# A change to a kernel

A Trainium2 kernel in raw Bass. Each change is traced through the code before it is run; then its result is given, and at the end why.

## The inputs

From the reference program:

~~~python
kernel_name = 'mk_gnn_preln_d2_gnn_r16_b816f7'
~~~

The reference program's inputs, by name, type and shape:

~~~text
x: float32 [6250, 128]
src: int32 [206250]
dst: int32 [206250]
L0_gnn_W_enc: float32 [128, 128]
L0_gnn_b_enc: float32 [128]
L0_gnn_msg_W1: float32 [2, 128, 256]
L0_gnn_msg_b1: float32 [2, 128]
L0_gnn_msg_W2: float32 [2, 128, 128]
L0_gnn_msg_b2: float32 [2, 128]
L0_gnn_upd_W: float32 [2, 128, 256]
L0_gnn_upd_b: float32 [2, 128]
L0_gnn_ln_g: float32 [2, 128]
L0_gnn_ln_b: float32 [2, 128]
L0_gnn_W_out: float32 [128, 128]
L0_gnn_b_out: float32 [128]
L1_gnn_Wl: float32 [3, 128, 128]
L1_gnn_bl: float32 [3, 128]
L1_gnn_Wr: float32 [3, 128, 128]
~~~

## The kernel

This version passes the check below. Parts that the changes do not touch are left out, as marked.

~~~python
from contextlib import ExitStack
import concourse.bass as bass
from concourse import mybir
F32 = mybir.dt.float32
BF16 = mybir.dt.bfloat16
I32 = mybir.dt.int32
F32R = mybir.dt.float32r
ALU = mybir.AluOpType
ACT = mybir.ActivationFunctionType
AX = mybir.AxisListType.X
N = 6250
E = 206250
D = 128
P = 125
NT = N // P
# ... lines 16 to 23 left out
CELL = 128
# ... lines 25 to 38 left out
RK = 10
COLS = RG * RK
BOTH = 2 * COLS
SORTS = NT // 2
FORE = RK // 2
WIN = 128 * RK
GW = 32
# ... lines 46 to 51 left out
SLOT = [0, 1, 2, 0, 1, 2, 3]
CELL_RING = 4
LEAD = 8
PAY = 30
# ... lines 56 to 61 stand in the diff
ENC, MSG, UPD_H, UPD_M, OUT, LIN_L, LIN_R = 0, 1, 5, 7, 9, 10, 13
NW = 16
CONSTANTS = 31
B_1, B_UPD, B_OUT, B_LIN = 0, 2, 4, 5
# ... lines 66 to 70 left out
PB = 5
STAGE0 = {name: PB + NT * k for k, name in enumerate(STAGES)}
TB = 10
# ... lines 74 to 78 left out
class Steps:
    def __init__(self, eng, sem):
        self.eng, self.sem, self.base, self.k, self.i, self.per = eng, sem, 0, 0, None, 0
    def now(self):
        return self.base + self.k if self.i is None else self.i * self.per + (self.base + self.k)
    def did(self, ins):
        ins.then_inc(self.sem, 1)
        self.k += 1
        return self.now()
    def after(self, value):
        self.eng.wait_ge(self.sem, value)
    def last(self):
        self.after(self.now())
    def enter(self, i, per):
        self.base, self.k, self.i, self.per = self.base + self.k, 0, i, per
    def leave(self, times):
        assert self.k == self.per, (self.k, self.per)
        self.base, self.k, self.i = self.base + times * self.per, 0, None
def build(nc, x, src, dst, W_enc, b_enc, msg_W1, msg_b1, msg_W2, msg_b2, upd_W, upd_b, ln_g, ln_b,
          W_out, b_out, Wl, bl, Wr, out):
    with ExitStack() as ctx:
        def sb(name, shape, dt=F32):
            return ctx.enter_context(nc.sbuf_tensor(name, shape, dt))
        def sem(name):
            return ctx.enter_context(nc.semaphore(name))
# ... lines 104 to 112 left out
        H = Hs[:, 1:NT + 1, :]
# ... lines 114 to 122 left out
        TAB = tabf[0:P, :].bitcast(BF16).rearrange("p (n t c d) -> p n t c d", n=2, t=NT, c=PARTS)
# ... lines 124 to 127 left out
        X = tabf[0:P, NT * 2 * D:NT * 3 * D].rearrange("p (t d) -> p t d", d=D)
# ... lines 129 to 137 left out
        before = sb("before", [P, P])
# ... lines 139 to 173 left out
        arena = sb("arena", [128, arena_words])
# ... lines 175 to 181 left out
            def carve(shape, dt=F32):
                n = 1
                for k in shape[1:]:
                    n *= k
                size = (n + 1) // 2 if dt == BF16 else n
                a = memory[0:shape[0], at[0]:at[0] + size]
                at[0] += size
                assert at[0] <= words, (at[0], words)
                if dt != F32:
                    a = a.bitcast(dt)[:, 0:n]
                dims = " ".join(f"d{k}" for k in range(1, len(shape)))
                return a.rearrange(f"p ({dims}) -> p {dims}", **{f"d{k}": shape[k] for k in range(1, len(shape))})
            return carve
        carve = carver(arena, arena_words)
# ... lines 196 to 200 left out
        carve = carver(arena, STAGE_WORDS)
# ... lines 202 to 206 left out
        carve = carver(arena, arena_words)
# ... lines 208 to 222 left out
        carve = carver(arena, arena_words)
# ... lines 224 to 230 left out
        carve = carver(arena[:, STAGE_WORDS:], arena_words - STAGE_WORDS)
# ... lines 232 to 234 left out
        carve = carver(tabf[:, half:2 * half], half)
        slist[1][1] = carve([128, 2, 4 * RG * CELL], BF16)
        stack_in = [carve([96, RG, D], BF16) for _ in range(2)]
        carve = carver(arena, arena_words)
# ... lines 239 to 242 left out
        carve = carver(Hf, NT * D)
        one_cell = carve([128, 2, COLS, NT], BF16)
        payload = carve([128, BOTH, PAY], BF16)
        one_slot1 = carve([128, COLS, CELL], BF16)
        carve = carver(AGGf, NT * W)
        one_slot0 = carve([128, COLS, CELL], BF16)
        ranks_bf = carve([128, 2, RG, RK * NT], BF16)
        prod = carve([128, COLS, NT], BF16)
        extra4 = carve([128, NT, RG, 2])
        one_slot = [one_slot0, one_slot1]
        carve = carver(tabf[:, (NW + L0) * D:half], half - (NW + L0) * D)
        from_slots = carve([128, RG, NT, KS], BF16)
        ovint = carve([128, RG, NT], I32)
        carve = carver(Hf, NT * D)
        dstl = carve([P, ET], I32)
        samp = carve([P, NT])
        carve = carver(AGGf, NT * W)
        less = carve([P, NT, RG * (NT + 2)], BF16)
        carve = carver(arena, arena_words)
        win = carve([128, 2, BOTH], I32)
        node = carve([128, 2, BOTH])
# ... lines 264 to 270 stand in the diff
        off2 = carve([128, 2, BOTH, 2], BF16)
        to2 = carve([128, 2, BOTH, 2], BF16)
        q1 = carve([128, BOTH, 2], BF16)
        rank = carve([128, BOTH])
        selfe = carve([128, 2, BOTH])
        others = carve([128, 2, BOTH])
        selfto = carve([128, 2, BOTH])
        quot = carve([128, 2, 3, BOTH])
        first = carve([128, 2, 3, BOTH])
        keep = carve([128, BOTH])
        code = carve([128, BOTH])
        code2 = carve([128, BOTH, 2], BF16)
        one_k = carve([128, BOTH, KW], BF16)
        placing = carve([128, BOTH])
        slot0 = carve([128, BOTH])
        over = carve([128, BOTH], BF16)
        otot = carve([128, 2 * RG], BF16)
        oslot = carve([128, BOTH])
        slot1 = carve([128, BOTH, 2], BF16)
# ... lines 290 to 306 left out
        psCell, psOver = bank[4:8], bank[7][:, 256:256 + BOTH]
# ... lines 308 to 380 left out
        o_s = sem("sort_source_tiles_ready")
        o_kj = sem("sort_slot_starts_ready")
        o_pool = sem("sort_gpsimd_step")
        o_ov = sem("sort_overflow_marked")
# ... lines 385 to 388 left out
        o_perm = sem("sort_slots_filled")
        o_S = sem("sort_slots_copied")
        o_turn = sem("sort_slots_turned")
# ... lines 392 to 397 stand in the diff
        f_table = sem("cells_source_rows_stored")
        f_list = [[sem(f"cells_slot_list_loaded{w}_{n}") for n in range(2)] for w in range(2)]
        f_cur = [sem(f"cells_tile_rows_copied{n}") for n in range(2)]
# ... lines 401 to 435 left out
        def hold(eng, name, s, value):
            eng.wait_ge(s, value)
            eng.sem_inc(gate[name], 1)
# ... lines 439 to 474 left out
        def twice(a):
            return a.rearrange("p (t o) -> p t o", o=1).to_broadcast([128, BOTH, 2])
        def sort_sp(sp, load_weights):
            def windows(at):
                for u in range(2):
                    for g in range(RG):
                        start = sp.value_load(loi[0:1, at(g, u)], min_val=0, max_val=E - WIN)
                        c = u * COLS + g * RK
# ... lines 483 to 485 left out
            windows(lambda g, u: slice(g * (NT + 2) + u, g * (NT + 2) + u + 1))
            load_weights()
            with sp.Fori(0, SORTS - 1) as i:
# ... lines 489 to 497 left out
        def sort_pool(pool, prepare_weights):
            step = Steps(pool, o_pool)
            def starts(m, v):
                hold(pool, "pool", o_s, m + 1)
                q = [quot[:, v, k, :] for k in range(3)]
                f = [first[:, v, k, :] for k in range(3)]
                a = step.did(pool.tensor_scalar(q[0], s_of[:, v], 0.25, -0.375, ALU.mult, ALU.add))
# ... lines 505 to 523 stand in the diff
                pe.wait_ge(o_less, c + 1)
                for t in range(c * TB, (c + 1) * TB):
                    m = pe.matmul(psCount[0:1, 0:RG * (NT + 2)], ones_bf[0:P, 0:1], less[:, t, :], start=t == 0, stop=t == NT - 1)
            m.then_inc(o_nless, 1)
# ... lines 528 to 550 left out
            def overflow(m):
                pe.wait_ge(o_ov, m + 1)
                at = psOver.rearrange("p (g k) -> p g k", k=RK)
                beyond = over.rearrange("p (g k) -> p g k", k=RK)
                pe.matmul(at, below_bf[:], otot.rearrange("p (g o) -> p g o", o=1).to_broadcast([128, 2 * RG, RK]), start=True, stop=False)
                for k in range(RK - 1):
# ... lines 557 to 564 stand in the diff
                    g = t // RK
                    m = pe.matmul(psSlot[:, g * PAY:(g + 1) * PAY], one_slot[u][:, t, :], payload[:, u * COLS + t, :], start=t == 0, stop=t == COLS - 1,
                                  skip_group_check=True)
                m.then_inc(o_perm, 1)
# ... lines 569 to 580 left out
            ranks(1, 1)
            pe.wait_ge(o_totc, 2)
            pe.wait_ge(o_rkc, 4)
            prepare_weights()
# ... lines 585 to 598 stand in the diff
                    turn(i * 2 + (k + 1))
# ... lines 600 to 611 stand in the diff
                m = pe.matmul(psCount[0:1, 480:481], ones[:, 0:1], placed[:, n:n + 1], start=n == 0, stop=n == 1)
            m.then_inc(o_nless, 1)
        def sort_act(act, prepare_weights):
            def totals(n, u, starting=False):
# ... lines 616 to 625 left out
            def store(m, v, at, tiles, stored):
# ... lines 627 to 630 left out
                act.copy(XT[:, tiles, :], psTurn[:, 256:512].rearrange("k (w p) -> k w p", w=2)[:, :, 0:P]).then_inc(o_ST, 1)
# ... lines 632 to 634 left out
            def keep_slots(n, u, tile, turned):
                if turned is not None:
                    hold(act, "act", o_turn, turned)
                hold(act, "act", o_perm, n + 1)
                act.copy(to_slots[:, :, tile, :], view[:, :, KW:KW + KS].rearrange("p g (o k) -> p g o k", o=1))
                act.copy(from_slots[:, :, tile, :], view[:, :, 0:KS].rearrange("p g (o k) -> p g o k", o=1))
                act.copy(extra4[:, tile, :, :], view[:, :, 2 * KW:PAY].rearrange("p (o g) e -> p o g e", o=1))
                act.copy(Sb[:, u], view[:, :, 0:2 * KW].rearrange("p g (a k) -> p a k g", a=2)[:, :, 0:KS, :]).then_inc(o_S, 1)
# ... lines 643 to 651 left out
            for m in range(2):
# ... lines 653 to 655 left out
                if m:
                    store(0, 0, slice(1, 3), slice(0, 2), None)
                for u in range(2):
                    keep_slots(2 * m + u, u, slice(2 * m + u, 2 * m + u + 1), 1 if m else None)
                act.wait_ge(s_h, 1)
                normalise(lambda w: slice(2 * m + w, 2 * m + w + 1))
            with act.Fori(0, SORTS // 2 - 1) as i:
# ... lines 663 to 671 left out
            m = SORTS - 1
            store(m - 1, 1, slice(2 * m - 1, 2 * m + 1), slice(2 * m - 2, 2 * m), 16 * (SORTS // 2))
            for u in range(2):
                keep_slots(2 * m + u, u, slice(2 * m + u, 2 * m + u + 1), m)
            normalise(lambda w: slice(2 * m + w, 2 * m + w + 1))
            store(m, 0, slice(2 * m + 1, 2 * m + 3), slice(2 * m, 2 * m + 2), 16 * (SORTS // 2))
            for u in range(2):
                act.wait_ge(o_store[u], 16 * (SORTS // 2 + 1))
        def sort_dve(dve, input_step):
# ... lines 681 to 685 left out
            for c in range(NB_LOOPS):
                at = slice(c * TB, (c + 1) * TB)
                dve.tensor_tensor(less[:, at, :], samp[:, at].rearrange("p (t o) -> p t o", o=1).to_broadcast(grid),
                                  starts_at[0:P].rearrange("p g t -> p (g t)").rearrange("p (o e) -> p o e", o=1).to_broadcast(grid), ALU.is_lt
                                  ).then_inc(o_less, 1)
            dve.wait_ge(o_nless, 1)
# ... lines 692 to 699 stand in the diff
                fr, to = node[:, 0, :], node[:, 1, :]
                t = [scale[:, k, :] for k in range(2)]
# ... lines 702 to 708 stand in the diff
                b = step.did(dve.tensor_tensor(to2[:, v], twice(local), twice(group0), ALU.subtract))
                step.after(a)
# ... lines 711 to 728 stand in the diff
                    step.last()
                if not starting:
                    dve.wait_ge(o_rank, n * 2 - 2)
                dve.tensor_tensor(pairs(one_cell[:, u]), columns(col1, NT, COLS), along(q1[:, u * COLS:(u + 1) * COLS], NT), ALU.is_equal
                                  ).then_inc(o_cell, 1)
            def pick_ranks(n, u):
                dve.wait_ge(o_rkc, n * 2 + 2)
                a = step.did(dve.tensor_tensor(pairs(prod), pairs(one_cell[:, u]),
                                               pairs(ranks_bf[:, u].rearrange("p g (k c) -> p (g k) c", c=NT)), ALU.mult))
                step.after(a)
# ... lines 739 to 751 stand in the diff
                with nc.allow_low_precision(reason="a count of at most ten"):
                    dve.tensor_reduce(otot, over.rearrange("p (g k) -> p g k", k=RK), AX, ALU.add).then_inc(o_ov, 1)
                step.after(b)
                b = step.did(dve.tensor_tensor(slot0, placing, keep, ALU.mult))
                step.after(c)
                c = step.did(dve.scalar_tensor_tensor(out=code2, in0=twice(over), scalar=float(KS), in1=twice(code), op0=ALU.mult, op1=ALU.add))
                step.after(b)
                step.did(dve.tensor_tensor(slot0, slot0, selfto[:, v], ALU.add))
                step.after(c)
# ... lines 761 to 768 stand in the diff
            def find_slots(m, starting=False):
                dve.wait_ge(o_ovr, m + 1)
                a = step.did(dve.scalar_tensor_tensor(out=oslot, in0=psOver, scalar=float(SPARE_J * GW + 1), in1=over, op0=ALU.add, op1=ALU.mult))
                step.after(a)
                a = step.did(dve.tensor_tensor(slot1, twice(slot0), twice(oslot), ALU.add))
                step.after(a)
                for u in range(2):
                    if not starting:
                        dve.wait_ge(o_perm, m * 2 + (u - 1))
                    dve.tensor_tensor(pairs(one_slot[u]), columns(col1, CELL, COLS), along(slot1[:, u * COLS:(u + 1) * COLS], CELL), ALU.is_equal
                                      ).then_inc(o_slot, 1)
# ... lines 780 to 793 stand in the diff
            for t in range(NT):
                input_step.did(dve.bn_stats(stats[:, t, :], X[:, t, :]))
            input_variance_dve(dve, input_step)
            sort_pair(0, 0, 0, True, slice(2, 4))
            dve.wait_ge(s_std, 1)
            a = input_step.did(dve.reciprocal(rstd[:], std[:]))
            input_step.after(a)
# ... lines 801 to 807 stand in the diff
            sort_pair(SORTS - 1, NT - 2, 0, False, None)
            dve.wait_ge(o_S, NT)
            spare = slice(SPARE_J * GW, (SPARE_J + 1) * GW)
            step.did(dve.tensor_scalar(filled, to_slots[:, :, 0:NT].rearrange("p g t k -> p g (t k)"), 0.0, None, ALU.is_gt))
            step.did(dve.tensor_reduce(selfs[:, 1:NT + 1], extra4[:, :, :, 0], AX, ALU.add))
            step.did(dve.scalar_tensor_tensor(out=ovf[spare], in0=extra4[spare, :, :, 1].rearrange("p t g -> p g t"), scalar=float(P),
                                              in1=from_slots[spare, :, :, SPARE], op0=ALU.mult, op1=ALU.add))
            step.last()
            step.did(dve.tensor_scalar(ovint[spare], ovf[spare], -1.0, 0.0, ALU.add, ALU.max))
            step.did(dve.tensor_reduce(placed[:, 1:2], selfs[:, 1:NT + 1], AX, ALU.add))
            step.last()
            dve.sem_inc(o_flag, 1)
            dve.tensor_reduce(placed[:, 0:1], filled.rearrange("p g e -> p (g e)"), AX, ALU.add).then_inc(o_flag, 1)
            dve.wait_ge(o_nless, 2)
            step.did(dve.tensor_scalar(missing[:, 0:1], psCount[0:1, 480:481], -1.0, float(E), ALU.mult, ALU.add))
# ... lines 823 to 854 left out
        def cells_sp(sp, l):
# ... lines 856 to 865 left out
            for u in range(2):
                sp.wait_ge(o_store[u], 16 * (SORTS // 2 + 1))
            for half in range(2):
                lists(2 * l, 0, half, slice(1, 2), visit_base(2 * l) + ahead(2 * l, 3))
            for c in range(NB_LOOPS):
# ... lines 871 to 875 left out
                if c == 2:
                    sp.wait_ge(f_stack[0], 128 * (l + 1))
                    stack(0, slice(0, 1), 1 + tiles_before(2 * l, False))
            sp.wait_ge(f_stack[1], 128 * (l + 1))
            for h in range(2):
# ... lines 881 to 887 left out
                def pair(i):
# ... lines 889 to 895 left out
                if h:
                    sp.wait_ge(f_toN, visit_done(NT - 1, kk - 1, 2, 3))
                    with sp.Fori(0, NT // 2 - 1) as i:
                        pair(i)
                else:
                    with sp.Fori(0, TB * (NB_LOOPS - 1) // 2 - 1) as i:
                        pair(i)
                    sp.wait_ge(f_stack[2], 64 * (l + 1))
                    with sp.Fori(TB * (NB_LOOPS - 1) // 2 - 1, NT // 2 - 1) as i:
                        pair(i)
                for half in range(2):
                    lists(kk, 1, half, slice(NT, NT + 1), visit_done(NT - 3, kk, part_end(kk, half), 3))
                    if half == 0:
                        stack(1, slice(NT - 1, NT), 1 + tiles_before(kk, False) + NT - 2)
                if h == 0:
                    rows_of_pair(slice(NT - 2, NT))
                    for half in range(2):
                        lists(kk + 1, 0, half, slice(1, 2), visit_done(NT - 2, kk, part_end(kk, half), 3))
                        if half == 0:
                            stack(0, slice(0, 1), 1 + tiles_before(kk, False) + NT - 1)
                else:
                    lists(kk, 0, 0, slice(NT, NT + 1), visit_done(NT - 2, kk, 2, 3))
        def cells_pool(pool, l):
# ... lines 919 to 932 left out
            def far_rows(t):
                tile = slice(t, t + 1) if isinstance(t, int) else bass.ds(t, 1)
# ... lines 935 to 938 left out
            own_slots(2 * l, slice(0, 1), 0, visit_base(2 * l) + ahead(2 * l, 1))
            own_rows(0, 0, 16 * (l * NT + 1), visit_base(2 * l) + ahead(2 * l, 2))
            for h in range(2):
# ... lines 942 to 945 left out
                def visit(i, w, to_next):
# ... lines 947 to 951 left out
                    if to_next:
                        next_kk = kk + 1 if h == 0 else kk
                        own_slots(next_kk, slice(0, 1) if h == 0 else slice(NT, NT + 1), 0, free)
                        own_rows(0, 0, None if h else 16 * ((kk + 1) * (NT // 2) + 1), used)
                        return
                    tile = slice(i * 2 + w + 1, i * 2 + w + 2) if isinstance(i, int) else bass.ds(i * 2 + (w + 1), 1)
                    own_slots(kk, tile, 1 - w, free)
                    own_rows(0, 1 - w, i * 16 + 16 * (kk * (NT // 2) + 1 + w), used)
                with pool.Fori(0, NT // 2 - 1) as i:
# ... lines 961 to 964 left out
        def cells_pe(pe, l):
            for h in range(2):
                kk = 2 * l + h
                n, ks = VISIT[h], HALVES[h]
                def gather(i, pos):
# ... lines 970 to 978 left out
                    for g in range(RG):
                        for p in range(PARTS):
                            for j in range(RG):
                                q = j * GW
                                s = 4 * k + j
                                if s < NT:
                                    fr, rows = toN[:, b, g * CELL + q:g * CELL + q + GW], TAB[:, 0, s, p, :]
                                elif j == SPARE_J:
                                    fr, rows = ident_bf[:, g * GW:(g + 1) * GW], ovrows[:, p, :]
                                else:
                                    continue
                                pe.matmul(psCell[b][q:q + GW, g * D:(g + 1) * D], fr, rows, start=g == 0 and p == 0, stop=False,
# ... lines 991 to 1012 left out
                with pe.Fori(0, NT) as i:
# ... lines 1014 to 1016 left out
        def cells_act(act, l):
            for h in range(2):
                kk = 2 * l + h
                act.wait_ge(f_sca, visit_base(kk))
                with act.Fori(0, NT) as i:
# ... lines 1022 to 1026 left out
        def cells_dve(dve, l):
            for h in range(2):
                kk = 2 * l + h
                n = VISIT[h]
                def by_node(i, w, pos):
# ... lines 1032 to 1038 left out
                    span = slice(c, c + RG * CELL)
                    dve.tensor_scalar(toN[:, SLOT[at]], slist[v][half][0:P, 0, span], row1[0:P, :], None, ALU.is_equal)
                    dve.tensor_scalar(toB[:, SLOT[at]], slist[v][half][0:96, 1, span], row32[:], None, ALU.is_equal).then_inc(f_toN, 1)
                def by_slot(i, w, pos):
# ... lines 1043 to 1046 left out
                    dve.tensor_tensor(toE[:, SLOT[at]], col1[:, 0:GW].rearrange("p (o e) -> p o e", o=1).to_broadcast([128, RG, GW]),
                                      curS[:, tile % 2, at, :].rearrange("p (g o) -> p g o", o=1).to_broadcast([128, RG, GW]),
                                      ALU.is_equal).then_inc(f_toE, 1)
# ... lines 1050 to 1061 left out
                with dve.Fori(0, NT // 2) as i:
# ... lines 1063 to 1070 left out
                sums(1, slice(NT, NT + 1), visit_done(NT - 1, kk, n - 1), (kk + 1) * NT + 1)
            dve.wait_ge(f_add[1], 1 + 2 * (l + 1) * (NT + 1))
            dve.wait_ge(f_add[0], 1 + 2 * (l + 1) * NT)
            dve.sem_inc(s_agg, 1)
        def kept_chunk(i, l, c):
            return i * (UNITS // 2) + ((l - 1) * PAIRED * (UNITS // 2) + c)
        def linear_sp(sp, l):
            if l == 0:
                with sp.Fori(0, PAIRED) as i:
# ... lines 1080 to 1086 left out
            with sp.Fori(0, PAIRED) as i:
# ... lines 1088 to 1099 left out
        def linear_pool(pool, l):
# ... lines 1101 to 1113 left out
            if l == 0:
# ... lines 1115 to 1121 left out
                own_slots(slice(0, 1), 0)
            hold(pool, "pool", h_rows, 32 * NB_LOOPS * (l + 1))
            with pool.Fori(0, PAIRED) as i:
# ... lines 1125 to 1134 left out
        def linear_pe(pe, l):
# ... lines 1136 to 1172 left out
            if l:
                pe.wait_ge(s_tab, (l + 1) * NB_LOOPS)
                with pe.Fori(0, PAIRED) as i:
# ... lines 1176 to 1180 left out
            with pe.Fori(0, PAIRED) as i:
# ... lines 1182 to 1184 left out
        def linear_act(act, l):
            if l:
                with act.Fori(0, PAIRED) as i:
# ... lines 1188 to 1191 left out
            with act.Fori(0, PAIRED) as i:
# ... lines 1193 to 1198 left out
        def counts_dve(dve, l):
            def onehots(i, pos):
# ... lines 1201 to 1204 left out
                for a, numbers in enumerate((col1, colg)):
                    o = dve.tensor_tensor(pairs(oneE[:, pos % RING, :, a, :]), columns(numbers, 126, GROUP),
                                          along(curS2[:, pos * GROUP:(pos + 1) * GROUP, a, :], 126), ALU.is_equal)
                o.then_inc(l_from, 1)
            def far_onehots(i, u):
                hold(dve, "dve", l_ovd[u], i + (l * PAIRED + 1))
                dve.tensor_scalar(ovone[:, u, :], colg[:], ovto[:, bass.ds(i * 2 + u, 1)], None, ALU.is_equal).then_inc(l_ovo[u], 1)
            def sums(i, at, u, pos):
                hold(dve, "dve", l_sum, group_done(i, l, pos))
                add = add_parts(i, l, u)
                dve.scalar_tensor_tensor(out=AGGs[:, at, 0:D], in0=Hs[:, at, :], scalar=selfs[0:P, at], in1=part_sums(u, 2, D),
                                         op0=ALU.mult, op1=ALU.add).then_inc(l_add, 1)
# ... lines 1217 to 1220 left out
            def sums_kept(i, at, u, q):
                hold(dve, "dve", l_unit, i * UNITS + ((l - 1) * PAIRED * UNITS + q + 1 + UNIT_RING))
                dve.scalar_tensor_tensor(out=AGGs[:, at, 0:D], in0=Hs[:, at, :], scalar=selfs[0:P, at], in1=part_sums(u, 1, D),
                                         op0=ALU.mult, op1=ALU.add).then_inc(l_add, 1)
                hold(dve, "dve", l_add, i * 2 + (4 * PAIRED + 2 + (l - 1) * (NT + 1) + (1 if u == 0 else 0) + 1))
                dve.tensor_tensor(AGGs[:, at, 0:D], AGGs[:, at, 0:D], part_sums(u, 0, D), ALU.add).then_inc(l_agg, 1)
            if l:
                with dve.Fori(0, PAIRED) as i:
# ... lines 1229 to 1236 left out
                sums_kept(PAIRED, slice(NT, NT + 1), 1, -1)
                dve.wait_ge(l_agg, 2 + (NT + 1) * (l + 1))
                dve.sem_inc(s_agg, 1)
                return
            dve.wait_ge(l_clear, 3)
            with dve.Fori(0, PAIRED) as i:
# ... lines 1243 to 1253 left out
            sums(PAIRED, slice(NT, NT + 1), 1, -1)
            dve.wait_ge(l_agg, 2 + (NT + 1) * (l + 1))
            dve.sem_inc(s_agg, 1)
        def general_sp(sp, k):
# ... lines 1258 to 1276 left out
            for u, to in enumerate((AGG, AGG1)):
                sp.dma_start(to, sums_dram[u][0:N, :].rearrange("(t p) d -> p t d", p=P)).then_inc(g_back, 16)
        def staged(name):
            return STAGE0[name] + 2 * STAGES.index(name)
        def stage_pool(pool, name, ready, value):
# ... lines 1282 to 1284 left out
            with pool.Fori(0, NB_LOOPS) as i:
# ... lines 1286 to 1289 left out
            pool.sem_inc(s_in, 2)
        def general_pool(pool, k):
# ... lines 1292 to 1300 left out
            with pool.Fori(0, PAIRS) as i:
# ... lines 1302 to 1321 left out
        def stage_pe(pe, name, products):
# ... lines 1323 to 1339 left out
            with pe.Fori(0, NB_LOOPS) as i:
# ... lines 1341 to 1344 left out
            pe.sem_inc(s_tT, 1)
        def general_pe(pe, k):
            done = 2 * PAIRS * k + 2
            with pe.Fori(0, PAIRS) as i:
# ... lines 1349 to 1360 left out
        def stage_act(act, name):
# ... lines 1362 to 1364 left out
            with act.Fori(0, NB_LOOPS) as i:
# ... lines 1366 to 1375 left out
            act.sem_inc(s_agg_in, 1)
        def general_act(act, k):
            done = 2 * PAIRS * k + 2
            with act.Fori(0, PAIRS) as i:
# ... lines 1380 to 1383 left out
        def input_variance_dve(dve, step):
# ... lines 1385 to 1387 left out
            b = step.did(dve.tensor_tensor(sq[:], even[:, :, 1], odd[:, :, 1], ALU.subtract))
            c = step.did(dve.tensor_tensor(var[:], even[:, :, 2], odd[:, :, 2], ALU.add))
            step.after(c)
            d = step.did(dve.tensor_scalar(mean[:], mean[:], 0.5, None, ALU.mult))
            e = step.did(dve.tensor_tensor(sq[:], sq[:], sq[:], ALU.mult))
            f = step.did(dve.tensor_scalar(var[:], var[:], 1.0 / D, None, ALU.mult))
            step.after(f)
            dve.scalar_tensor_tensor(out=var[:], in0=sq[:], scalar=0.25, in1=var[:], op0=ALU.mult, op1=ALU.add
                                     ).then_inc(s_var, 1)
        def duo(q):
            return slice(2 * q, 2 * q + 2)
        def block_of(c):
            return slice(c * TB, (c + 1) * TB)
# ... lines 1401 to 1403 left out
        def update_pe(pe, l, q):
            pe.wait_ge(m_aTc, l * DUOS + q + 1)
            reused(pe, m_zs, l * DUOS + q - 1)
            for w in range(2):
                to = psZ[q % 2][0:P, w * D:(w + 1) * D]
                pe.matmul(to, HT[:, 2 * q + w, :], wT[:, UPD_H + l, :], start=True, stop=False)
                m = pe.matmul(to, aT[:, q % 2, w, 0:P], wM[:, l, :], start=False, stop=True)
# ... lines 1411 to 1433 left out
        def first_pe(pe):
            pe.wait_ge(o_ST, SORTS)
# ... lines 1436 to 1537 left out
        def statistics_dve(dve, step, c, value):
# ... lines 1539 to 1541 left out
            a = step.did(dve.tensor_tensor(sq[:, at], even[:, :, 1], odd[:, :, 1], ALU.subtract))
            b = step.did(dve.tensor_tensor(var[:, at], even[:, :, 2], odd[:, :, 2], ALU.add))
            step.did(dve.tensor_tensor(mean[:, at], even[:, :, 1], odd[:, :, 1], ALU.add))
            step.after(a)
            a = step.did(dve.tensor_tensor(sq[:, at], sq[:, at], sq[:, at], ALU.mult))
            step.after(a)
            dve.scalar_tensor_tensor(out=var[:, at], in0=sq[:, at], scalar=D / 4.0, in1=var[:, at], op0=ALU.mult, op1=ALU.add).then_inc(s_var, 1)
        def scale_dve(dve, step, c, n):
# ... lines 1550 to 1552 left out
            step.after(a)
            dve.scalar_tensor_tensor(out=shift[:, at], in0=mean[:, at], scalar=-0.5, in1=rstd[:, at], op0=ALU.mult, op1=ALU.mult).then_inc(m_rs, 1)
        def split_dve(dve, l, p):
# ... lines 1556 to 1566 left out
            if 0 <= p - SPLIT < DUOS:
# ... lines 1568 to 1571 left out
                dve.tensor_tensor(rests[:, q % 3].rearrange("p t n d -> p n t d"), raws[:, q % 3].rearrange("p t n d -> p n t d"),
                                  TAB[:, :, duo(q), 0, :], ALU.subtract).then_inc(m_rest, 1)
# ... lines 1574 to 1578 left out
        def between_dve(dve, step, l):
            last = l + 1 == L0
            if l == 0:
# ... lines 1582 to 1586 left out
                step.after(a)
# ... lines 1588 to 1627 left out
        def rest_block_dve(dve, c):
            at = block_of(c)
            dve.wait_ge(m_hi, L0 * DUOS + c + 1)
            dve.tensor_tensor(AGG[:, at, 0:D], H[:, at, :], TAB[:, 0, at, 0, :], ALU.subtract).then_inc(m_rest, 1)
        def low_block_dve(dve, c):
# ... lines 1633 to 1635 left out
            dve.tensor_tensor(TAB[:, 0, at, 2, :], AGG[:, at, 0:D], TAB[:, 0, at, 1, :], ALU.subtract).then_inc(s_tab, 1)
        def low_pool(pool, l, q):
            hold(pool, "pool", m_mid, l * DUOS + q + 1)
            pool.tensor_tensor(TAB[:, :, duo(q), 2, :], rests[:, q % 3].rearrange("p t n d -> p n t d"), TAB[:, :, duo(q), 1, :], ALU.subtract
                               ).then_inc(m_low, 1)
        def first_pool(pool):
            hold(pool, "pool", o_ST, SORTS)
# ... lines 1643 to 1646 left out
        def between_pool(pool, l):
            last = l + 1 == L0
            def bias_rows(q):
                if l * DUOS + q - 2 > 0:
                    hold(pool, "pool", m_zs, l * DUOS + q - 2)
                for w in range(2):
                    o = pool.tensor_scalar(spread[:, q % 3, w, :], b2upd[:, l, :], degc[:, 2 * q + w:2 * q + w + 1], None, ALU.mult)
# ... lines 1654 to 1673 left out
        def linear_dve(dve, step, l):
            base, last = STAGE0[f"lin{l}"], l == L1 - 1
            with dve.Fori(0, NB_LOOPS) as i:
                step.enter(i, (3 if last else 2) * TB)
                now = {}
                for t in range(TB + 3):
                    if t >= 3:
                        dve.wait_ge(s_dve, now[t - 3, 1])
                        dve.sem_inc(s_tE, 1)
# ... lines 1683 to 1685 left out
                    if 1 <= t <= TB:
                        r = t - 1
                        to = raw[:, r % PB, 0:1, :] if last else H[:, bass.ds(i * TB + r, 1), :]
                        hold(dve, "dve", s_dve, now[r, 0])
                        now[r, 1] = step.did(dve.scalar_tensor_tensor(
                            out=to, in0=psO[r % PB][0:P, 0:D].rearrange("p (o d) -> p o d", o=1), scalar=invdeg[:, bass.ds(i * TB + r, 1)],
# ... lines 1692 to 1699 left out
            if last:
                dve.sem_inc(s_fin, 1)
# ... lines 1702 to 1711 left out
        def table_dve(dve, step, l):
            step.last()
            for c in range(NB_LOOPS + 1):
# ... lines 1715 to 1717 left out
                if c >= 1:
# ... lines 1719 to 1721 left out
                    dve.tensor_tensor(TABR[:, at, 1, :], H[:, at, :], TABR[:, at, 0, :].bitcast(F32), ALU.subtract).then_inc(s_tab, 1)
        def general_dve(dve, step, k):
            tables = 2 if k < L0 else 1
            done = 2 * PAIRS * k + 2
            with dve.Fori(0, PAIRS) as i:
# ... lines 1727 to 1732 left out
                for u in range(2):
                    dve.wait_ge(g_dve, now[u])
                    dve.tensor_scalar(drep[:, u, :], ones[0:P, 0:P], dcol[:, u:u + 1], None, ALU.mult).then_inc(g_drep, 1)
                for u in range(2):
                    dve.wait_ge(g_dT, i * 2 + (u - 1 + done))
                    dve.tensor_scalar(same[:, u, :], psD[u][0:P, 0:P], dcol[:, u:u + 1], None, ALU.is_equal).then_inc(g_same, 1)
# ... lines 1739 to 1746 left out
                for u in range(2):
                    dve.wait_ge(g_dve, now[u])
                    dve.wait_ge(g_add[k // 2][u], i * 16 + added(k))
                    dve.scalar_tensor_tensor(out=widx[:, u:u + 1], in0=wsel[:, u, 1:2], scalar=wsel[:, u, 0:1],
                                             in1=dcol[:, u:u + 1], op0=ALU.mult, op1=ALU.add).then_inc(g_widx, 1)
# ... lines 1752 to 1773 left out
        def _(sp):
            sp.dma_start(dstl, dst.rearrange("(p t) -> p t", p=P)).then_inc(o_dst, 16)
            for fr, to in rows_of_x(x, X):
                sp.dma_start(to, fr).then_inc(s_x, 16)
# ... lines 1778 to 1793 left out
            def load_weights():
                for to, fr in loads:
                    sp.dma_start(to, fr).then_inc(s_w, 16)
# ... lines 1797 to 1806 left out
            for fr, to in rows_of_x(x, X):
                sp.dma_start(to, fr).then_inc(s_x, 16)
# ... lines 1809 to 1814 left out
            for to, fr in rows_of_x(out, X):
                sp.dma_start(to, fr).then_inc(s_out, 16)
            sp.wait_ge(s_out, 32)
        @block.gpsimd
        def _(pool):
# ... lines 1820 to 1837 left out
            for g in range(RG):
                pool.tensor_scalar(starts_at[:, g, :], tilei[:, 0, :], float(g * GW), None, ALU.add).then_inc(s_pset, 1)
# ... lines 1840 to 1849 left out
            pool.sem_inc(s_const, 1)
            for empty in (s_in, s_tT, s_tC, s_tO, s_tE):
                pool.sem_inc(empty, PB)
            for empty in (g_msg, g_widx, g_same, g_cp, g_sum, l_agg):
                pool.sem_inc(empty, 2)
            for empty in (l_from, l_C, l_Cc, l_sum):
                pool.sem_inc(empty, BODY)
            for empty in (f_toN, f_toE, f_gat, f_msg, f_sca):
                pool.sem_inc(empty, LEAD)
            for empty in f_add + l_ovd + f_cur[1:]:
                pool.sem_inc(empty, 1)
            pool.sem_inc(o_store[1], 16)
            for stored in l_keep:
                pool.sem_inc(stored, 16)
            for widened in l_cast:
                pool.sem_inc(widened, KEPT_BUFFERS)
            pool.sem_inc(l_unit, UNIT_RING)
            pool.memset(to_slots[:, :, NT, :], 0.0)
            pool.memset(selfs[:, 0:1], 0.0)
            def prepare_weights():
                hold(pool, "pool", s_w, 16 * LOADS)
                for l, c in enumerate([C_B2 + l for l in range(L0)] + [C_ENC]):
                    pool.tensor_scalar(b2rep[:, l, :], ones[:, 0:P], cols[:, c:c + 1], None, ALU.mult).then_inc(s_b2, 1)
# ... lines 1873 to 1990 left out
~~~

## The check

Each version is built for the chip and then run in the instruction-level simulator with its race detector on. The run must end, and the outputs must be finite and agree with the reference within bounds. A version can fail by a data race, a semaphore race, a deadlock, NaN or inf, wrong values, a read of memory that it has not written, or a refusal by the build. The simulator fills memory that was never written with NaN and refuses most reads of bytes that still belong to an earlier tile. The race detector takes semaphore waits and drains, with what follows from them, as order. Queue order serves between TensorE's matmuls and transposes, except in the row-tile case below; on another engine it does not order a compute instruction's write after an earlier compute instruction's read, whatever the distance. It also counts as data races, when nothing orders them, two engines on one PSUM bank and 32-partition quadrant, reads included; two matmuls from different row tiles of one tiling mode into one bank and quadrant; and two Pool instructions in which different Q7 cores both read or both write the same 16 partitions, the cores being counted from each operand's start partition. A wait on an engine's compute instruction covers its earlier compute instructions. Most reads of SBUF or PSUM bytes last written under another tensor's name are refused, padding included.

## Change 1, to the kernel above

~~~diff
--- before.py
+++ after.py
@@ -56,6 +56,7 @@
 KW = 14
 TURNED = 2 * KS * RG
 FOLD = NT // 4 * 2
+FOLD2 = (NT - FOLD) // 4 * 2
 MAGIC = 1.5 * 2.0 ** 23
 assert ET % SAMPLE == 0 and BODY % RING == 0 and 4 * FULL + 2 == NT and KS == FULL + 1
 assert NT * P == N and ET * P == E and NT % 2 == 0 and ET % 2 == 0
@@ -264,7 +265,8 @@
         s_of = carve([128, 2, BOTH])
         scale = carve([128, 2, BOTH])
         local = carve([128, BOTH])
-        loops = carve([128, BOTH])
+        differ = carve([128, BOTH])
+        minus = carve([128, BOTH])
         inside = carve([128, 2, BOTH])
         group0 = carve([128, BOTH])
         group1 = carve([128, BOTH])
@@ -392,6 +394,7 @@
         o_ST = sem("sort_turned_copied")
         o_store = [sem(f"sort_slots_stored{u}") for u in range(2)]
         o_dve = sem("sort_vector_step")
+        o_pay = sem("sort_loop_and_overflow_payload_ready")
         o_flag = sem("sort_overflow_fill_and_flag_ready")
         f_stack = [sem(f"cells_stack_stored{c}") for c in range(3)]
         f_stk = [sem(f"cells_tile_rows_loaded{w}") for w in range(2)]
@@ -505,19 +508,37 @@
                 step.did(pool.tensor_scalar(f[0], s_of[:, v], float(GW), 1.0, ALU.mult, ALU.add))
                 hold(pool, "pool", o_pool, a)
                 a = step.did(pool.tensor_scalar(q[1], q[0], MAGIC, None, ALU.add))
+                step.did(pool.tensor_tensor(selfe[:, v], inside[:, 1, :], others[:, v], ALU.subtract))
                 hold(pool, "pool", o_pool, a)
                 a = step.did(pool.tensor_scalar(q[2], q[1], MAGIC, None, ALU.subtract))
+                step.did(pool.tensor_scalar(minus, s_of[:, v], -float(P), None, ALU.mult))
                 hold(pool, "pool", o_pool, a)
                 a = step.did(pool.tensor_scalar(f[1], q[2], float(4 * GW), None, ALU.mult))
+                step.did(pool.tensor_tensor(selfto[:, v], selfe[:, v], local, ALU.mult))
                 hold(pool, "pool", o_pool, a)
-                pool.tensor_tensor(f[2], f[0], f[1], ALU.subtract).then_inc(o_kj, 1)
+                a = step.did(pool.tensor_tensor(f[2], f[0], f[1], ALU.subtract))
+                hold(pool, "pool", o_pool, a)
+                pool.tensor_tensor(off2[:, v], twice(minus), twice(node[:, 0, :]), ALU.add).then_inc(o_kj, 1)
+            def payload_ends(m, v, starting=False):
+                if not starting:
+                    hold(pool, "pool", o_perm, m * 2)
+                a = step.did(pool.tensor_copy(payload[:, :, 2 * KW], selfe[:, v]))
+                hold(pool, "pool", o_ov, m + 1)
+                hold(pool, "pool", o_pool, a)
+                pool.tensor_tensor(payload[:, :, 2 * KW + 1], over, s_of[:, v], ALU.mult).then_inc(o_pay, 1)
             starts(0, 0)
             prepare_weights()
-            with pool.Fori(0, SORTS // 2) as i:
-                step.enter(i, 2 * 5)
+            starts(1, 1)
+            payload_ends(0, 0, True)
+            with pool.Fori(0, SORTS // 2 - 1) as i:
+                step.enter(i, 2 * (9 + 1))
                 for k in range(2):
-                    starts(i * 2 + (k + 1), 1 - k)
-                step.leave(SORTS // 2)
+                    starts(i * 2 + (k + 2), k)
+                    payload_ends(i * 2 + (k + 1), 1 - k)
+                step.leave(SORTS // 2 - 1)
+            starts(SORTS - 1, 0)
+            payload_ends(SORTS - 2, 1)
+            payload_ends(SORTS - 1, 0)
         def sort_pe(pe, prepare_weights):
             pe.wait_ge(s_const, 1)
             for c in range(NB_LOOPS):
@@ -557,8 +578,10 @@
                     o = pe.matmul(at[:, :, k + 1:RK], ident_bf[:], beyond[:, :, k:k + 1].to_broadcast([128, 2 * RG, RK - 1 - k]),
                                   start=False, stop=k == RK - 2)
                 o.then_inc(o_ovr, 1)
-            def fill(n, u, starting=False):
+            def fill(n, u, pair, starting=False):
                 pe.wait_ge(o_slot, n + 1)
+                if u == 0:
+                    pe.wait_ge(o_pay, pair + 1)
                 if not starting:
                     pe.wait_ge(o_S, n)
                 for t in range(COLS):
@@ -585,14 +608,14 @@
             overflow(0)
             for u in range(2):
                 ranks(2 + u, u)
-            fill(0, 0, True)
-            fill(1, 1)
+            fill(0, 0, 0, True)
+            fill(1, 1, 0)
             overflow(1)
             turn(0, True)
             for u in range(2):
                 ranks(4 + u, u)
             for u in range(2):
-                fill(2 + u, u)
+                fill(2 + u, u, 1)
             with pe.Fori(0, SORTS // 2 - 1) as i:
                 for k in range(2):
                     overflow(i * 2 + (k + 2))
@@ -600,12 +623,12 @@
                     for u in range(2):
                         ranks(i * 4 + (2 * k + u + 6), u)
                     for u in range(2):
-                        fill(i * 4 + (2 * k + u + 4), u)
+                        fill(i * 4 + (2 * k + u + 4), u, i * 2 + (k + 2))
             m = SORTS - 1
             overflow(m)
             turn(m - 1)
             for u in range(2):
-                fill(2 * m + u, u)
+                fill(2 * m + u, u, m)
             turn(m)
             pe.wait_ge(o_flag, 2)
             for n in range(2):
@@ -692,8 +715,12 @@
             step.did(dve.tensor_scalar(lo[:], psCount[0:1, 0:RG * (NT + 2)], float(SAMPLE), float(1 - SAMPLE), ALU.mult, ALU.add))
             step.last()
             dve.tensor_scalar(loi[:], lo[:], 0.0, float(E - WIN), ALU.max, ALU.min).then_inc(o_lo, 1)
-            def find_cells(m, v, tiles):
+            def find_cells(m, v, tiles, level):
                 dve.wait_ge(o_win, m * (4 * RG * 16) + 4 * RG * 16)
+                if level:
+                    dve.wait_ge(o_kj, m)
+                if level > 1:
+                    dve.wait_ge(o_pay, m - 1)
                 a = step.did(dve.tensor_scalar(node, win, 1.0, None, ALU.add))
                 step.after(a)
                 dve.sem_inc(o_read, 1)
@@ -702,7 +729,7 @@
                 a = step.did(dve.tensor_scalar(t[0], fr, 1.0 / P, -((P + 1) / 2) / P, ALU.mult, ALU.add))
                 b = step.did(dve.tensor_tensor(local.rearrange("p (u c) -> p u c", u=2), to.rearrange("p (u c) -> p u c", u=2),
                                                tilec[:, 0, tiles].rearrange("p (u o) -> p u o", o=1).to_broadcast([128, 2, COLS]), ALU.subtract))
-                step.did(dve.tensor_tensor(loops, fr, to, ALU.is_equal))
+                step.did(dve.tensor_tensor(differ, fr, to, ALU.not_equal))
                 step.after(a)
                 a = step.did(dve.tensor_scalar(t[1], t[0], MAGIC, None, ALU.add))
                 step.after(b)
@@ -711,18 +738,13 @@
                 a = step.did(dve.tensor_scalar(s_of[:, v], t[1], MAGIC, None, ALU.subtract))
                 step.after(b)
                 b = step.did(dve.tensor_tensor(inside[:, 0, :], to2[:, v, :, 0], group1, ALU.is_le))
-                step.after(a)
-                dve.sem_inc(o_s, 1)
-                step.did(dve.scalar_tensor_tensor(out=off2[:, v], in0=twice(s_of[:, v]), scalar=-float(P), in1=twice(fr), op0=ALU.mult, op1=ALU.add))
                 step.after(b)
                 b = step.did(dve.scalar_tensor_tensor(out=inside[:, 1, :], in0=to2[:, v, :, 0], scalar=1.0, in1=inside[:, 0, :],
                                                       op0=ALU.is_ge, op1=ALU.mult))
                 step.after(b)
-                b = step.did(dve.tensor_tensor(selfe[:, v], loops, inside[:, 1, :], ALU.mult))
+                b = step.did(dve.tensor_tensor(others[:, v], inside[:, 1, :], differ, ALU.mult))
                 step.after(b)
-                b = step.did(dve.tensor_tensor(others[:, v], inside[:, 1, :], selfe[:, v], ALU.subtract))
-                step.did(dve.tensor_tensor(selfto[:, v], selfe[:, v], local, ALU.mult))
-                step.after(b)
+                dve.sem_inc(o_s, 1)
                 step.did(dve.scalar_tensor_tensor(out=q1, in0=twice(s_of[:, v]), scalar=1.0, in1=twice(others[:, v]), op0=ALU.add, op1=ALU.mult))
             def mark_cells(n, u, starting=False):
                 if u == 0:
@@ -739,13 +761,17 @@
                 dve.sem_inc(o_prod, 1)
                 a = step.did(dve.tensor_tensor(prod[:, :, 0:FOLD], prod[:, :, 0:FOLD], prod[:, :, NT - FOLD:NT], ALU.add))
                 step.after(a)
-                a = step.did(dve.tensor_reduce(rank[:, u * COLS:(u + 1) * COLS], prod[:, :, 0:NT - FOLD], AX, ALU.add))
+                a = step.did(dve.tensor_tensor(prod[:, :, 0:FOLD2], prod[:, :, 0:FOLD2], prod[:, :, NT - FOLD - FOLD2:NT - FOLD], ALU.add))
+                step.after(a)
+                a = step.did(dve.tensor_reduce(rank[:, u * COLS:(u + 1) * COLS], prod[:, :, 0:NT - FOLD - FOLD2], AX, ALU.add))
                 step.after(a)
             def place(m, v, starting=False):
                 a = step.did(dve.scalar_tensor_tensor(out=keep, in0=rank, scalar=float(GW), in1=others[:, v], op0=ALU.is_lt, op1=ALU.mult))
                 dve.wait_ge(o_kj, m + 1)
                 b = step.did(dve.tensor_tensor(placing, rank, first[:, v, 2, :], ALU.add))
                 step.after(a)
+                if not starting:
+                    dve.wait_ge(o_pay, m)
                 a = step.did(dve.tensor_tensor(over, others[:, v], keep, ALU.subtract))
                 c = step.did(dve.scalar_tensor_tensor(out=code, in0=quot[:, v, 2, :], scalar=1.0, in1=keep, op0=ALU.add, op1=ALU.mult))
                 step.after(a)
@@ -761,8 +787,6 @@
                 c = step.did(dve.tensor_tensor(pairs(one_k), columns(col1, KW, BOTH), along(code2, KW), ALU.is_equal))
                 if not starting:
                     dve.wait_ge(o_perm, m * 2)
-                step.did(dve.tensor_copy(payload[:, :, 2 * KW], selfe[:, v]))
-                step.did(dve.tensor_tensor(payload[:, :, 2 * KW + 1], over, s_of[:, v], ALU.mult))
                 step.after(c)
                 step.did(dve.tensor_tensor(pairs(payload[:, :, 0:KW]), pairs(one_k), along(off2[:, v], KW), ALU.mult))
                 step.did(dve.tensor_tensor(pairs(payload[:, :, KW:2 * KW]), pairs(one_k), along(to2[:, v], KW), ALU.mult))
@@ -780,14 +804,14 @@
             def sort_pair(m, n, v, starting, follow):
                 pick_ranks(n, 0)
                 if follow is not None:
-                    find_cells(m + 1, 1 - v, follow)
+                    find_cells(m + 1, 1 - v, follow, 1 if starting else 2)
                 pick_ranks(n + 1, 1)
                 place(m, v, starting)
                 if follow is not None:
                     for u in range(2):
                         mark_cells(n + (u + 2), u)
                 find_slots(m, starting)
-            find_cells(0, 0, slice(0, 2))
+            find_cells(0, 0, slice(0, 2), 0)
             for u in range(2):
                 mark_cells(u, u, True)
             dve.wait_ge(s_x, 32)
@@ -801,7 +825,7 @@
             dve.scalar_tensor_tensor(out=shift[:], in0=mean[:], scalar=-1.0, in1=rstd[:], op0=ALU.mult, op1=ALU.mult).then_inc(s_h, 1)
             sort_pair(1, 2, 1, False, slice(4, 6))
             with dve.Fori(0, SORTS // 2 - 1) as i:
-                step.enter(i, 2 * (14 + 6 + 12 + 2))
+                step.enter(i, 2 * (11 + 8 + 10 + 2))
                 for k in range(2):
                     sort_pair(i * 2 + (k + 2), i * 4 + (2 * k + 4), k, False, bass.ds(i * 4 + (2 * k + 6), 2))
                 step.leave(SORTS // 2 - 1)
~~~

### Trace

1. Hunks in order.
   - `FOLD2` is a new constant.
   - `loops` leaves the arena and `differ` and `minus` enter it, a net 80 words per partition.
   - Semaphore `o_pay` is new.
   - Pool `starts` gains `selfe`, `minus`, `selfto` and `off2`. `payload_ends` is new and writes payload columns 28 and 29. The Pool loop is reshaped.
   - PE `fill` takes `pair` and waits on `o_pay`.
   - `find_cells` gains waits on `o_kj` and `o_pay`, loses `off2`, `selfe` and `selfto`, and increments `o_s` later.
   - `pick_ranks` gains a second fold.
   - `place` gains an `o_pay` wait and loses two payload writes.
   - The DVE step constant changes.

2. Constants. NT = 50, so FOLD = 24 and FOLD2 = 26 // 4 * 2 = 12. The first fold adds 26:50 onto 0:24 and leaves 0:26. The second adds 14:26 onto 0:12 and leaves 0:14, which is the reduced span `NT - FOLD - FOLD2`. Does bf16 rounding lose anything? `prod` is a rank times a one-hot over the 50 tiles, so each sum has at most one nonzero term. The `step.after(a)` lines sit between the fold, the second fold and the reduce. Exact and ordered.

3. Arithmetic. `others = inside1 * differ` keeps non-loops, and `selfe = inside1 - others` gives inside1 times equality, the old product. `minus + fr` with `minus = -P * s_of` is the old `off2`, exact small integers before the bf16 write. `selfto = selfe * local` is unchanged.

4. Step counts. Pool `starts` has q0, f0, q1, `selfe`, q2, `minus`, f1, `selfto`, f2, which is nine `did`, and `payload_ends` has one: 2 * (9 + 1) = 20 holds. DVE `find_cells` drops `off2`, `selfe` and `selfto`: 14 - 3 = 11. Two `pick_ranks` go from 3 to 4 each: 8. `place` loses two: 10. `leave` asserts agree.

5. Pool trips. SORTS = 25 and the loop runs 11 trips. Before it stand starts 0, starts 1, ends 0. Trip 0 gives starts 2, ends 1, starts 3, ends 2. Trip 5 gives starts 12, ends 11, starts 13, ends 12. Trip 10 gives starts 22, ends 21, starts 23, ends 22. The tail gives starts 24, ends 23, ends 24. Each m occurs once, with v = m mod 2: `starts(i * 2 + (k + 2), k)` and `payload_ends(i * 2 + (k + 1), 1 - k)`. The base before the loop is 19 and the loop values are `i * 20 + 19 + k`, so the `o_pool` waits match.

6. Order inside `starts`. `selfto` reads `selfe`: the hold before f1 waits for q2, issued after `selfe`, so `selfe` is complete. `off2` reads `minus`: the hold before it waits for f2, which is after `minus`. The Trainium skill warns that consecutive Pool instructions are not a barrier between cores, but these dependencies all have waits. All the operands shown start at partition 0, so each core keeps its own 16 partitions. None is in PSUM. Zero-step inputs through `twice` and bf16 outputs are plain elementwise operands.

7. Can DVE overwrite what Pool still reads? `find_cells(M)` writes `node`, `local` and `inside`, single-buffered. Pool reads them in `starts(M - 1)`, whose last instruction increments `o_kj` to M. `dve.wait_ge(o_kj, m)` with m = M comes before the first write. For M = 0 nothing precedes; for M = 1 level 1 waits `o_kj` >= 1. `others[v]` was read in `starts(M - 2)`, also covered.

8. `s_of[v]` is also read by `payload_ends(M - 2)`, which brings `o_pay` to M - 1. The level 2 wait `dve.wait_ge(o_pay, m - 1)` matches. M = 2 waits for 1, and M = 24 waits for 23, from ends 22. M = 1 touches the unused half.

9. Can Pool overwrite what DVE or Pool still reads? `starts(M)` writes `selfe[v]`, `selfto[v]`, `off2[v]`, `quot[v]` and `first[v]`. Their DVE readers are in `place(M - 2)`, before `find_cells(M)`, whose later `step.after(b)` precedes `dve.sem_inc(o_s, 1)`. Pool's own reader of `selfe[v]` is ends M - 2, chained through `o_pay`, then `o_s`. `minus` in `starts(M)` follows `off2(M - 1)` through the `o_kj` wait in `find_cells(M)`, then `hold(pool, "pool", o_s, m + 1)`. That closes the single buffer.

10. Removed DVE waits. The `step.after(a)` for `s_of` is gone. The wait on `inside[:, 0, :]`, issued later, covers it before `o_s` rises and before `q1` reads `s_of`. `others` is waited for before `sem_inc`. So Pool finds `s_of`, `others`, `inside` and `local` complete.

11. Payload. Ends m writes columns 28 and 29 after `o_perm` >= 2m, so both fills of pair m - 1 have finished. DVE writes 0:28, which are distinct bytes (0 to 55 against 56 to 59 of each 60). `fill(2m, 0, m)` waits `o_pay` >= m + 1, whose increment also covers the preceding copy; `fill(2m + 1)` follows on PE. The calls pass 0, 1, `i * 2 + (k + 2)`, and 24. All 30 columns are written before the first read.

12. `over` has one buffer. Ends m reads it after `o_ov` >= m + 1, attached to the reduce after the write. `place(m)` waits `o_pay` >= m before overwriting it, and that is ends m - 1. DVE's uses of `selfto`, `off2`, `quot` and `first` in `place(m)` stand after `o_kj` >= m + 1.

13. Could the waits form a cycle? Take m = 1. Ends 0 needs `o_ov` 1 from `place(0)`, which needs only starts 0. Starts 1 needs `find_cells(1)`, which stands before `place(0)` and needs `o_kj` 1. `find_cells(2)` needs ends 0 and starts 1, both earlier on Pool than starts 2. `place(1)` needs `o_perm` 2; fill 0 and fill 1 need ends 0 and the slots of pair 0. In general ends m needs starts m + 1, fed by `find_cells(m + 1)`, which DVE issues before `place(m)`. PE reaches `fill(m)` after `ranks` of m + 1, fed by `mark_cells` before `find_slots(m)`. At the end, starts 24 needs `find_cells(24)` in pair 23, then ends 23 and 24 need pairs 23 and 24. No cycle appears. `prepare_weights` on Pool first holds `s_w`, fed by loads that SP issues before its window loop.

14. Later reuse. Pool's last reads end with `o_pay` 25, waited for before `fill(48)`, hence before `o_perm`, `o_S` and the DVE's `o_S` >= 50. Later arena and Hf writers behind these are ordered. `o_pay` and `o_kj` each have one incrementing engine with monotone waits, so no semaphore race appears.

15. Space. The net growth is 320 bytes per partition, and `arena_words` is in lines left out, so the total cannot be formed. The new names are written whole before being read.

16. Weighing. No fault found. The riskiest new access is Pool's read of the single buffers `node` and `local` beside the next `find_cells`; `dve.wait_ge(o_kj, m)` closes it, as `dve.wait_ge(o_pay, m)` does for `over`. The remaining doubt is the unseen arena layout. The forecast is a pass.

Verdict before the run: it passes the check (chance of passing: 88 in 100).

### Result

The version passed the check.

## Why change 1 passed

A near version failed with a data race:

~~~text
RaceCondition: Single-core race (core 0)
WRITE(arena) without proper synchronization with prior op READ(arena) which is Pool instruction #68, but this WRITE is only synchronized with Pool instructions through #66.
Prior Instruction I-1734 :  PL TensorTensor out=[dt.bfloat16@Hf_set+4029:[[13056, 128], [30, 80]]] in=[dt.bfloat16@arena_set+8160:[[23580, 128], [1, 80]], dt.float32@arena_set+320:[[11790, 128], [1, 80]]] op=AluOpType.mult  update:S[sort_loop_and_overflow_payload_ready]++1
[cut]
~~~

From that version to this one:

~~~diff
--- before.py
+++ after.py
@@ -716,8 +716,10 @@
             step.last()
             dve.tensor_scalar(loi[:], lo[:], 0.0, float(E - WIN), ALU.max, ALU.min).then_inc(o_lo, 1)
-            def find_cells(m, v, tiles, starting=False):
+            def find_cells(m, v, tiles, level):
                 dve.wait_ge(o_win, m * (4 * RG * 16) + 4 * RG * 16)
-                if not starting:
+                if level:
                     dve.wait_ge(o_kj, m)
+                if level > 1:
+                    dve.wait_ge(o_pay, m - 1)
                 a = step.did(dve.tensor_scalar(node, win, 1.0, None, ALU.add))
                 step.after(a)
@@ -803,5 +805,5 @@
                 pick_ranks(n, 0)
                 if follow is not None:
-                    find_cells(m + 1, 1 - v, follow)
+                    find_cells(m + 1, 1 - v, follow, 1 if starting else 2)
                 pick_ranks(n + 1, 1)
                 place(m, v, starting)
@@ -810,5 +812,5 @@
                         mark_cells(n + (u + 2), u)
                 find_slots(m, starting)
-            find_cells(0, 0, slice(0, 2), True)
+            find_cells(0, 0, slice(0, 2), 0)
             for u in range(2):
                 mark_cells(u, u, True)
~~~

The tightest place is the double-buffered `s_of`. `payload_ends(m, v)` now makes Pool read `s_of[:, v]` after `starts(m + 1)`, and `find_cells(m + 2)` on DVE rewrites that half. In `find_cells(m)`, `dve.wait_ge(o_kj, m)` covers Pool only as far as `starts(m - 1)`. The new `if level > 1:` with `dve.wait_ge(o_pay, m - 1)` covers `payload_ends(m - 2)`, the last Pool reader.

The near version lacked that wait. Its message names the read: the multiply that updates `sort_loop_and_overflow_payload_ready`, with an input at arena word 320. `win` and `node` take 160 words each, so 320 is the v = 0 half of `s_of`. The write is cut from the message; it is likely `s_of[:, v]` in `find_cells(2)`. On Pool, `starts(1)` ends with `off2`, then `payload_ends(0, 0, True)` issues a copy and the multiply. That fits an order reaching #66 and missing #68: with `off2` as #66, the copy and the multiply would be #67 and #68. The other input, `over`, is guarded by `dve.wait_ge(o_pay, m)` in `place`, which the diff between versions leaves alone.

The rule comes from the check and the message: a DVE write needs a wait that covers Pool's earlier read. The skill's picture of independent engines synchronised by semaphores agrees.

On a chip. No chip run of this version is shown, and a pass in the simulator leaves that open.

The trace in hindsight. The forecast was right, and step 8 decided it: it names `payload_ends(M - 2)` as a reader of `s_of[v]` and matches "M = 2 waits for 1" to the code. That is the hazard the near version met. Step 16 ranks the read of `node` and `local` as riskiest and names the wait for `over` beside it; those waits hold too, while the tested one is step 8's.

Recounted: FOLD2 12, reduced span 14, Pool 20 per trip, DVE 11 + 8 + 10 + 2, eleven trips, `o_pay` reaching 25.

Step 14's later writers and step 15's arena total rested on left-out lines; the pass settles the total, and the writers on the paths that this run executed in the simulator, as it does step 13's search for cycles.

To carry over. When work on a double-buffered array moves to another engine and one read lands after that engine's next stage, check that the wait before the buffer is rewritten covers that late read, not only the stage's own completion semaphore.
